# A change to a kernel

A Trainium2 kernel in Tile for eight cores. Each change is traced through the code before it is run; then its result is given, and at the end why.

## The inputs

From the reference program:

~~~python
kernel_name = 'mk_prb_d1_jaxref_r8_a74348'
~~~

The reference program's inputs, by name, type and shape, before any split over the cores:

~~~text
L0_attn_x: bfloat16 [8, 512, 128]
L0_attn_Wqkv: bfloat16 [384, 128]
L0_attn_bqkv: bfloat16 [384]
L0_attn_Wo: bfloat16 [128, 128]
L0_attn_bo: bfloat16 [128]
L0_ffn_Wqkv: bfloat16 [6, 128, 3072]
L0_ffn_q_scale: bfloat16 [6, 64]
L0_ffn_k_scale: bfloat16 [6, 64]
L0_ffn_Wo: bfloat16 [6, 1024, 128]
L0_ffn_ln_g: bfloat16 [6, 128]
L0_ffn_ln_b: bfloat16 [6, 128]
L0_ffn_W1: bfloat16 [6, 128, 682]
L0_ffn_b1: bfloat16 [6, 682]
L0_ffn_W2: bfloat16 [6, 341, 128]
L0_ffn_b2: bfloat16 [6, 128]
~~~

## The kernel

This version passes the check below. Parts that the changes do not touch are left out, as marked.

~~~python
import math
import numpy as np
import concourse.bass as bass
import concourse.tile as tile
from concourse import mybir
BF = mybir.dt.bfloat16
F32 = mybir.dt.float32
A = mybir.AluOpType
AF = mybir.ActivationFunctionType
NPBF = mybir.dt.np(BF)
DEPTH, NH, DH, S, D, NI = 6, 16, 64, 512, 128, 341
MB = [(0, 128), (128, 128), (256, 85)]
HT = 256
def input_shard_spec():
    return {"L0_attn_x": (("core_a", "core_b", "hbm"), None, None)}
def _tables():
    half = np.arange(0, DH, 2, dtype=np.float64)
    inv_freq = 1.0 / 10000.0 ** (half / DH)
    t = np.arange(S, dtype=np.float64)
    fr = t[:, None] * inv_freq[None, :]
    base = (half + 0.4 * DH) / (1.4 * DH)
    sc = base[None, :] ** ((t[:, None] - S // 2) / 16.0)
    cos, sin = np.cos(fr).T, np.sin(fr).T
    sc = sc.T
    tab = np.stack([cos * sc, sin * sc, cos / sc, sin / sc], 0)
    tab = np.concatenate([tab, tab, tab, tab], 1)
    return tab.astype(NPBF)
def _masks():
    p = np.arange(128)[:, None]
    i = np.arange(64)[None, :]
    m0 = np.where((p >= i) & (p <= i + 32), 0.0, -1e30)
    m1 = np.where((p >= i + 32) & (p <= i + 64), 0.0, -1e30)
    mf = np.where(p >= 32, m0, -1e30)
# ... lines 34 to 39 stand in the diff
    PS = bass.MemoryType.PSUM
    tabD = nc.inline_tensor(_tables(), name="rot_tables")
    maskD = nc.inline_tensor(_masks(), name="band_masks")
    identD = nc.inline_tensor(np.eye(128).astype(NPBF), name="ident_bf")
    identFD = nc.inline_tensor(np.eye(128).astype(np.float32), name="ident_f32")
    cenD = nc.inline_tensor((np.eye(128) - 1.0 / 128).astype(NPBF), name="center")
    e4 = np.zeros((128, 32), np.float32)
    for p in range(128):
        e4[p, p // 32::4] = 1.0
    e4D = nc.inline_tensor(e4.astype(NPBF), name="onehot_pair")
    bc = np.zeros((128, 4, 128), np.float32)
    for hg in range(4):
        for p in range(128):
            bc[32 * hg + p // 32, hg, p] = 1.0
    bcD = nc.inline_tensor(bc.astype(NPBF), name="onehot_bcast")
    oh = np.zeros((128, 4, 32), np.float32)
    for hg in range(4):
        oh[:, hg, hg::4] = 1.0
    ohD = nc.inline_tensor(oh.astype(NPBF), name="onehot_head")
    import contextlib
    st = contextlib.ExitStack()
    with st:
        cst = st.enter_context(tc.tile_pool(name="cst", bufs=1))
# ... lines 63 to 71 stand in the diff
        def act(*a, **k):
            return nc.scalar.activation(*a, **k)
# ... lines 74 to 80 stand in the diff
        ident = cst.tile([128, 128], BF, name="ident")
        nc.sync.dma_start(ident[:], identD[:, :])
        identF = cst.tile([128, 128], F32, name="identF")
        nc.sync.dma_start(identF[:], identFD[:, :])
        wqkv, wo, w1, w2 = [], [], [], []
        Wq, Wod, W1d, W2d = ins["L0_ffn_Wqkv"], ins["L0_ffn_Wo"], ins["L0_ffn_W1"], ins["L0_ffn_W2"]
        def load_layer(l, q=nc.sync):
            t = wp.tile([128, 3072], BF, name="wqkv_", tag="wqkv")
            for half in range(2):
                q.dma_start(t[:, 1024 * half:1024 * half + 1024].rearrange("p (h j) -> p h j", j=32),
                                  Wq[l][:, 0:2048].rearrange("p (h x j) -> p x h j", x=2, j=32)[:, half])
            q.dma_start(t[:, 2048:3072], Wq[l][:, 2048:3072])
            wqkv.append(t)
            t = wp.tile([128, 8, 128], BF, name="wo_", tag="wo")
            q.dma_start(t[:], Wod[l].rearrange("(p r) d -> r p d", r=128))
            wo.append(t)
            t = wp.tile([128, 682], BF, name="w1_", tag="w1")
            q.dma_start(t[:], W1d[l])
            w1.append(t)
            t = wp.tile([128, 3, 128], BF, name="w2_", tag="w2")
            q.dma_start(t[:, 0:2, :], W2d[l][0:256].rearrange("(m r) d -> r m d", r=128))
            q.dma_start(t[0:85, 2, :], W2d[l][256:341])
            w2.append(t)
        load_layer(0)
        tabs = cst.tile([128, 4, S], BF, name="tabs")
        nc.sync.dma_start(tabs[:], tabD[:, :, :].rearrange("k p t -> p k t"))
        vp = cst.tile([6, 13, 128], BF, name="vp")
        nc.vector.memset(vp[:], 0.0)
        qs, ks = ins["L0_ffn_q_scale"], ins["L0_ffn_k_scale"]
        for i, src in ((0, qs), (2, ks)):
            for half in range(2):
                nc.scalar.dma_start(vp[:, i + half, :].rearrange("l (g j) -> l g j", j=32),
                                    src[:, 32 * half:32 * half + 32].unsqueeze(1).to_broadcast([6, 4, 32]))
# ... lines 114 to 117 left out
        for m, (o, n) in enumerate(MB):
            nc.scalar.dma_start(vp[:, 7 + m, 0:n], b1[:, o:o + n])
            nc.scalar.dma_start(vp[:, 10 + m, 0:n], b1[:, NI + o:NI + o + n])
        masks = cst.tile([128, 2, 512], BF, name="masks")
        nc.sync.dma_start(masks[:], maskD[:, :, :].rearrange("k p t -> p k t"))
        e4t = cst.tile([128, 32], BF, name="e4t")
        nc.sync.dma_start(e4t[:], e4D[:, :])
        bct = cst.tile([128, 4, 128], BF, name="bct")
        nc.sync.dma_start(bct[:], bcD[:, :, :])
        oht = cst.tile([128, 4, 32], BF, name="oht")
        nc.sync.dma_start(oht[:], ohD[:, :, :])
        cen = cst.tile([128, 128], BF, name="cen")
        nc.sync.dma_start(cen[:], cenD[:, :])
        o128 = cst.tile([128, 128], BF, name="o128")
        nc.vector.memset(o128[:], 1.0 / 128)
        eps = cst.tile([128, 1], F32, name="eps")
        nc.vector.memset(eps[:], 1e-5)
        nb32 = cst.tile([128, 1], F32, name="nb32")
        nc.vector.memset(nb32[:], -32.0 * math.log(2.0))
        nb64 = cst.tile([128, 1], F32, name="nb64")
        nc.vector.memset(nb64[:], -64.0 * math.log(2.0))
        wm = cst.tile([128, 3, 128], BF, name="wm")
        nc.scalar.dma_start(wm[:], ins["L0_attn_Wqkv"][:, :].rearrange("(k p) d -> p k d", p=128))
        wom = cst.tile([128, 16, 32], BF, name="wom")
        nc.gpsimd.memset(wom[:], 0.0)
        nc.scalar.dma_start(wom[:, :, 0:8], ins["L0_attn_Wo"][:, :].rearrange("o (r e) -> o r e", e=8))
        bqk = cst.tile([128, 2, 16], BF, name="bqk")
        nc.gpsimd.memset(bqk[:], 0.0)
        bm = ins["L0_attn_bqkv"][:].rearrange("(r c) -> c r", c=24)
        for g in range(4):
            for i in range(2):
                with nc.allow_non_contiguous_dma(reason="small bias"):
                    nc.scalar.dma_start(bqk[32 * g:32 * g + 8, i, :], bm[8 * i:8 * i + 8, :])
        bv = cst.tile([128, 4, 8], BF, name="bv")
        bvs = ins["L0_attn_bqkv"][:].rearrange("(b g c) -> g b c", g=4, c=24)
        for g in range(4):
            nc.scalar.dma_start(bv[32 * g:32 * g + 32, :, :], bvs[g:g + 1, :, 16:24].to_broadcast([32, 4, 8]))
        bo = cst.tile([128, 1], BF, name="bo")
        nc.scalar.dma_start(bo[:], ins["L0_attn_bo"][:].unsqueeze(1))
        X = [cst.tile([128, S], F32, name=f"X{i}") for i in range(2)]
        xs = [cst.tile([128, S], BF, name=f"xs{i}") for i in range(2)]
# ... lines 159 to 165 stand in the diff
        for c in range(4):
            nc.vector.bn_stats(stt[:, c, :], xf[:, c, :])
            nc.vector.bn_aggr(mv[:, c, :], stt[:, c, :])
# ... lines 169 to 175 stand in the diff
            nc.tensor.transpose(pt[:, 0:128], xn[:, c, :], identF[:])
            nc.vector.tensor_copy(X[0][:, 128 * c:128 * c + 128], pt[:, 0:128])
        def shift_copy(Xt, xst, lo, hi):
            nc.vector.tensor_copy(xst[0:64, lo:hi], Xt[0:64, lo:hi])
            a = max(lo, 1)
            nc.vector.tensor_copy(xst[64:128, a:hi], Xt[64:128, a - 1:hi - 1])
        shift_copy(X[0], xs[0], 0, 256)
        shift_copy(X[0], xs[0], 256, 512)
        nc.vector.tensor_copy(xnT[:], X[0][:])
        pv_ = gen.tile([128, 13, 8], BF, name="pv_", tag="gen")
        for i in range(13):
            nc.tensor.transpose(pv_[:, i, 0:6], vp[:, i, :], ident[0:6, 0:6])
        vec = cst.tile([128, 13, 6], F32, name="vec")
        nc.vector.tensor_copy(vec[:], pv_[:, :, 0:6])
        lnb = cst.tile([128, 6], BF, name="lnb")
# ... lines 191 to 198 stand in the diff
                    nc.vector.tensor_scalar(t[:, 4 * k + half, :], tabs[:, 2 * k, :], vec[:, 2 * k + half, l:l + 1], None, A.mult)
                    nc.vector.tensor_scalar(t[:, 4 * k + 2 + half, :], tabs[:, 2 * k + 1, :], vec[:, 2 * k + half, l:l + 1],
                                            -1.0 if half else 1.0, A.mult, A.mult)
            rt.append(t)
            t = wp.tile([128, 682], BF, name="w1g_", tag="w1g")
            nc.vector.tensor_scalar(t[:], w1[l][:], vec[:, 4, l:l + 1], None, A.mult)
            w1g.append(t)
            pb = gen.tile([128, 6], F32, name="pb", tag="gen")
            for m, (o, n) in enumerate(MB):
                nc.tensor.matmul(pb[0:n, m:m + 1], lhsT=w1[l][:, o:o + n], rhs=lnb[:, l:l + 1], start=True, stop=True)
                nc.tensor.matmul(pb[0:n, 3 + m:4 + m], lhsT=w1[l][:, NI + o:NI + o + n], rhs=lnb[:, l:l + 1], start=True, stop=True)
            t = wp.tile([128, 6], F32, name="b1p_", tag="b1p")
            for m, (o, n) in enumerate(MB):
                nc.vector.tensor_tensor(t[0:n, m:6:3], pb[0:n, m:6:3], vec[0:n, 7 + m:13:3, l], A.add)
            b1p.append(t)
        K = [kp.tile([128, 2, 4, 32 + S], BF, name="K", tag="K") for i in range(2)]
        for t in K:
            nc.gpsimd.memset(t[:, :, :, 0:32], 0.0)
# ... lines 217 to 277 stand in the diff
                    else:
                        nc.gpsimd.dma_start(vs[0:32, :], vnat_prev[(l, c - 1)][96:128, :])
# ... lines 280 to 328 stand in the diff
                            for q in range(2):
                                for hh in range(2):
                                    pair = 2 * hg + q
                                    nc.tensor.matmul(po[64 * hh:64 * hh + 64, hg, q, :],
# ... lines 333 to 474 stand in the diff
            pt = gen.tile([128, 128], F32, name="ptf", tag="gen")
            nc.tensor.transpose(pt[:], attnT[:, 128 * c:128 * c + 128], identF[:])
            nc.vector.tensor_tensor(mine[:, c, :], pt[:], x_tok[:, c, :], A.add)
        every = kp.tile([128, 8, 512], BF, name="every", tag="K")
        with tc.collective(replica_groups=[list(range(8))], shared_outs=[every[:]], sems=1) as cc:
            (recv,) = cc.sems
            cc.remote_dma_broadcast_einops(every[:], mine[:].rearrange("p c d -> p (c d)"), remote_sem=recv, repeat="R p f -> S p R f")
            cc.wait_inc(recv, 16, acquire=[every[:]])
        nc.sync.dma_start(out.rearrange("b (c p) d -> p b c d", p=128), every[:].rearrange("p b (c d) -> p b c d", c=4))
~~~

## The check

Each version is built for the chip and then run in the instruction-level simulator with its race detector on. The run must end, and the outputs must be finite and agree with the reference within bounds. A version can fail by a data race, a semaphore race, a deadlock, NaN or inf, wrong values, a read of memory that it has not written, or a refusal by the build. The simulator fills memory that was never written with NaN and refuses most reads of bytes that still belong to an earlier tile. Tile gives a tile its slot at its first write; tiles of one tag take their slots in the order in which the code first writes them, while other ready work may be reordered; a deadlock over slots is found when the kernel is built.

## Change 1, to the kernel above

~~~diff
--- before.py
+++ after.py
@@ -34,6 +34,36 @@
     full = np.broadcast_to(np.stack([m0, m1], 1)[:, None], (128, 4, 2, 64))
     first = np.broadcast_to(np.stack([mf, m1], 1)[:, None], (128, 4, 2, 64))
     return np.stack([full, first], 0).reshape(2, 128, 512).astype(NPBF)
+class Op:
+    def __init__(self, eng, cost, deps=(), alloc=None, free=(), lat=0.0):
+        self.eng, self.cost, self.deps, self.alloc, self.free, self.lat = eng, cost, deps, alloc, free, lat
+        self.end = 0.0
+class Merger:
+    SYNC = 0.15
+    def __init__(self, caps):
+        self.eng = {}
+        self.slots = {k: [0.0] * n for k, n in caps.items()}
+    def start(self, op):
+        t = self.eng.get(op.eng, 0.0)
+        for d in op.deps:
+            t = max(t, d.end + self.SYNC)
+        if op.alloc:
+            pool, n = op.alloc
+            fr = sorted(self.slots[pool])
+            if len(fr) < n:
+                return None
+            t = max(t, fr[n - 1] + self.SYNC)
+        return t
+    def emit(self, op):
+        t = self.start(op)
+        if op.alloc:
+            pool, n = op.alloc
+            self.slots[pool] = sorted(self.slots[pool])[n:]
+        self.eng[op.eng] = t + op.cost
+        op.end = t + op.cost + op.lat
+        for d in op.free:
+            pool, n = d.alloc
+            self.slots[pool] += [op.end] * n
 def kernel(tc, ins, outs):
     nc = tc.nc
     out = outs[0]
@@ -63,9 +93,9 @@
         wp = st.enter_context(tc.tile_pool(name="wp", bufs=2))
         kp = st.enter_context(tc.tile_pool(name="kp", bufs=2))
         sb = st.enter_context(tc.tile_pool(name="sb", bufs=2))
-        sm = st.enter_context(tc.tile_pool(name="sm", bufs=2))
-        gen = st.enter_context(tc.tile_pool(name="gen", bufs=3, space=PS))
-        pss = st.enter_context(tc.tile_pool(name="pss", bufs=3, space=PS))
+        sm = st.enter_context(tc.tile_pool(name="sm", bufs=1))
+        gen = st.enter_context(tc.tile_pool(name="gen", bufs=4, space=PS))
+        pss = st.enter_context(tc.tile_pool(name="pss", bufs=2, space=PS))
         psm = st.enter_context(tc.tile_pool(name="psm", bufs=1, space=PS))
         small = psm.tile([128, 2, HT], F32, name="small")
         pnd = st.enter_context(tc.tile_pool(name="pnd", bufs=1, space=PS))
@@ -74,7 +104,7 @@
         def after(later, earlier):
             tc.add_manual_dep(later.ins, earlier.ins.name,
                               mybir.DependencyInfo(mybir.DependencyClass.NoSync, mybir.DependencyReason.DATA), reason="order")
-        drp = st.enter_context(tc.tile_pool(name="drp", bufs=4, space=bass.MemoryType.DRAM))
+        drp = st.enter_context(tc.tile_pool(name="drp", bufs=2, space=bass.MemoryType.DRAM))
         nc.scalar.preload_act_table_set("natural_log_exp_and_others")
         x_tok = cst.tile([128, 4, 128], BF, name="x_tok")
         nc.sync.dma_start(x_tok[:], ins["L0_attn_x"][0].rearrange("(c p) d -> p c d", p=128))
@@ -159,7 +189,7 @@
         xnT = cst.tile([128, S], BF, name="xnT")
         for t in xs:
             nc.vector.memset(t[64:128, 0:1], 0.0)
-        xf = sb.tile([128, 4, 128], F32, name="xf", tag="rd")
+        xf = sb.tile([128, 4, 128], F32, name="xf", tag="xf", bufs=1)
         nc.vector.tensor_copy(xf[:], x_tok[:])
         stt = sm.tile([128, 4, 6], F32, name="stt")
         mv = cst.tile([128, 4, 2], F32, name="mv")
@@ -169,7 +199,7 @@
         rs = cst.tile([128, 4], F32, name="rs")
         nc.scalar.activation(rs[:], mv[:, :, 1], AF.Ln, bias=eps[:])
         nc.scalar.activation(rs[:], rs[:], AF.Exp, scale=-0.5)
-        xn = sb.tile([128, 4, 128], F32, name="xn", tag="rd")
+        xn = sb.tile([128, 4, 128], F32, name="xn", tag="xf", bufs=1)
         for c in range(4):
             nc.vector.tensor_scalar(xn[:, c, :], xf[:, c, :], mv[:, c, 0:1], rs[:, c:c + 1], A.subtract, A.mult)
             pt = gen.tile([128, 512], F32, name="pt", tag="gen")
@@ -191,8 +221,6 @@
         nc.vector.tensor_copy(lnb[:], vec[:, 5, :])
         rt, w1g, b1p = [], [], []
         def prep_layer(l):
-            if l > 0:
-                load_layer(l, nc.gpsimd)
             t = wp.tile([128, 8, S], BF, name="rt_", tag="rt")
             for k in range(2):
                 for half in range(2):
@@ -217,61 +245,125 @@
         vnat_prev = {}
         def half_stream(hf):
             lo = HT * hf
+            T = lambda n: f"{n}{hf}"
+            dx0 = []
             for l in range(DEPTH):
-                W = wqkv[l]
                 xsl = xs[0]
                 Kt = K[l % 2]
+                Ks = Kt[:, :, :, 32 + lo:32 + lo + HT]
+                small_ = small[:, hf, :]
                 def table(k):
                     return rt[l][:, k:k + 2, lo:lo + HT].unsqueeze(2).to_broadcast([128, 2, 4, HT])
-                raws, rbs = [None, None], [None, None]
-                Ks = Kt[:, :, :, 32 + lo:32 + lo + HT]
-                qa = sb.tile([128, 2, 4, HT], BF, name="qa", tag="qa", bufs=2)
-                for kind in (1, 0):
-                    raw = sb.tile([128, 2, 4, HT], BF, name="raw", tag="raw", bufs=3)
-                    n2 = small[:, hf, :]
+                raw, rb, m2t = {}, {}, {}
+                evs = {0: [], 1: []}
+                def project(kind, j):
+                    if j == 0:
+                        raw[kind] = sb.tile([128, 2, 4, HT], BF, name="raw", tag=T("raw"), bufs=2)
+                    for half in range(2):
+                        p = Op("PE", 0.43, dx0, alloc=("gen", 1))
+                        yield p
+                        ps = gen.tile([128, 2, HT], F32, name="psqk", tag="gen")
+                        for i in range(2):
+                            col = 1024 * half + 512 * kind + 128 * (2 * j + i)
+                            nc.tensor.matmul(ps[:, i, :], lhsT=wqkv[l][:, col:col + 128], rhs=xsl[:, lo:lo + HT], start=True, stop=True)
+                        e = Op("ACT", 0.48, [p], free=[p])
+                        yield e
+                        act(raw[kind][:, half, 2 * j:2 * j + 2, :], ps[:], AF.Copy)
+                        evs[kind].append(e)
+                def square(kind, j, out):
+                    q = Op("DVE", 0.6, evs[kind][2 * j:2 * j + 2])
+                    yield q
+                    sq = sb.tile([128, 2, 2, HT], BF, name="sq", tag=T("sq"), bufs=2)
+                    nc.vector.tensor_tensor(sq[:], raw[kind][:, :, 2 * j:2 * j + 2, :], raw[kind][:, :, 2 * j:2 * j + 2, :], A.mult)
+                    n = Op("PE", 0.43, [q])
+                    yield n
+                    for half in range(2):
+                        for i in range(2):
+                            hg = 2 * j + i
+                            nc.tensor.matmul(small_[32 * hg:32 * hg + 32], lhsT=e4t[:], rhs=sq[:, half, i, :],
+                                             start=(half == 0), stop=(half == 1), tile_position=(0, 32 * hg), skip_group_check=True)
+                    out.append(n)
+                def norm(kind, deps, out):
+                    o1 = Op("DVE", 0.33, deps)
+                    yield o1
+                    n2s = sm.tile([128, HT], F32, name="n2s", tag=T("n2s"))
+                    nc.vector.tensor_scalar(n2s[:], small_, 1e-24, None, A.max)
+                    o2 = Op("ACT", 0.31 + 0.05 + 0.31, [o1])
+                    yield o2
+                    act(n2s[:], n2s[:], AF.Ln)
+                    rc = sm.tile([128, HT], BF, name="rc", tag=T("rc"))
+                    act(rc[:], n2s[:], AF.Exp, scale=-0.5)
+                    out += [o2, rc]
+                def spread(kind, o2, rc, out):
+                    rb[kind] = sb.tile([128, 4, HT], BF, name="rb", tag=T("rb"), bufs=2)
+                    ps_ = []
                     for j in range(2):
-                        for half in range(2):
-                            ps = gen.tile([128, 2, HT], F32, name="psqk", tag="gen")
-                            for i in range(2):
-                                col = 1024 * half + 512 * kind + 128 * (2 * j + i)
-                                nc.tensor.matmul(ps[:, i, :], lhsT=W[:, col:col + 128], rhs=xsl[:, lo:lo + HT], start=True, stop=True)
-                            act(raw[:, half, 2 * j:2 * j + 2, :], ps[:], AF.Copy)
-                        sq = sb.tile([128, 2, 2, HT], BF, name="sq", tag="sq", bufs=2)
-                        nc.vector.tensor_tensor(sq[:], raw[:, :, 2 * j:2 * j + 2, :], raw[:, :, 2 * j:2 * j + 2, :], A.mult)
-                        for half in range(2):
-                            for i in range(2):
-                                hg = 2 * j + i
-                                nc.tensor.matmul(n2[32 * hg:32 * hg + 32], lhsT=e4t[:], rhs=sq[:, half, i, :],
-                                                 start=(half == 0), stop=(half == 1), tile_position=(0, 32 * hg), skip_group_check=True)
-                    n2s = sm.tile([128, HT], F32, name="n2s")
-                    nc.vector.tensor_scalar(n2s[:], n2, 1e-24, None, A.max)
-                    act(n2s[:], n2s[:], AF.Ln)
-                    rc = sm.tile([128, HT], BF, name="rc")
-                    act(rc[:], n2s[:], AF.Exp, scale=-0.5)
-                    rb = sb.tile([128, 4, HT], BF, name="rb", tag="rb", bufs=3)
-                    for j in range(2):
+                        p = Op("PE", 0.43, [o2], alloc=("gen", 1))
+                        yield p
                         pb_ = gen.tile([128, 2, HT], F32, name="pb_", tag="gen")
                         for i in range(2):
                             nc.tensor.matmul(pb_[:, i, :], lhsT=bct[:, 2 * j + i, :], rhs=rc[:], start=True, stop=True)
-                        act(rb[:, 2 * j:2 * j + 2, :], pb_[:], AF.Copy)
-                    o = Ks if kind else qa[:]
-                    m2 = sb.tile([128, 2, 4, HT], BF, name="m2", tag="m2", bufs=2)
-                    nc.vector.tensor_tensor(o, raw[:], table(4 * kind), A.mult)
-                    nc.vector.tensor_tensor(m2[:], raw[:], table(4 * kind + 2), A.mult)
+                        ps_.append((p, pb_))
+                    for j, (p, pb_) in enumerate(ps_):
+                        e = Op("ACT", 0.48, [p], free=[p])
+                        yield e
+                        act(rb[kind][:, 2 * j:2 * j + 2, :], pb_[:], AF.Copy)
+                        out.append(e)
+                qa = None
+                def rot_mul(kind, o):
+                    r = Op("DVE", 1.13, evs[kind])
+                    yield r
+                    nc.vector.tensor_tensor(o, raw[kind][:], table(4 * kind), A.mult)
+                    r = Op("DVE", 1.13)
+                    yield r
+                    m2t[kind] = sb.tile([128, 2, 4, HT], BF, name="m2", tag=T("m2"), bufs=1)
+                    nc.vector.tensor_tensor(m2t[kind][:], raw[kind][:], table(4 * kind + 2), A.mult)
+                def rot_add(kind, o):
+                    r = Op("DVE", 1.2)
+                    yield r
                     for half in range(2):
-                        nc.vector.tensor_tensor(o[:, half], o[:, half], m2[:, 1 - half], A.add)
-                    nc.vector.tensor_tensor(o, o, rb[:].unsqueeze(1).to_broadcast([128, 2, 4, HT]), A.mult)
-                    yield
-                vns, vss = [], []
+                        nc.vector.tensor_tensor(o[:, half], o[:, half], m2t[kind][:, 1 - half], A.add)
+                def rot_norm(kind, o, deps, out):
+                    r = Op("DVE", 1.13, deps)
+                    yield r
+                    nc.vector.tensor_tensor(o, o, rb[kind][:].unsqueeze(1).to_broadcast([128, 2, 4, HT]), A.mult)
+                    out.append(r)
+                n2k, nk, n2q, nq, rbk, rbq, Kd, Qd = [], [], [], [], [], [], [], []
+                yield from project(1, 0)
+                yield from project(1, 1)
+                yield from square(1, 0, n2k)
+                yield from square(1, 1, n2k)
+                yield from norm(1, n2k, nk)
+                yield from project(0, 0)
+                yield from rot_mul(1, Ks)
+                yield from spread(1, nk[0], nk[1], rbk)
+                yield from project(0, 1)
+                yield from square(0, 0, n2q)
+                yield from square(0, 1, n2q)
+                yield from norm(0, n2q, nq)
+                yield from rot_add(1, Ks)
+                yield from rot_norm(1, Ks, rbk, Kd)
+                yield from spread(0, nq[0], nq[1], rbq)
+                qa = sb.tile([128, 2, 4, HT], BF, name="qa", tag=T("qa"), bufs=1)
+                yield from rot_mul(0, qa[:])
+                vns, vss, vd = [], [], []
                 for cc in range(HT // 128):
                     c = lo // 128 + cc
-                    vn = sb.tile([128, 1024], BF, name="vn", tag="vn", bufs=4)
+                    vn = sb.tile([128, 1024], BF, name="vn", tag=T("vn"), bufs=3)
+                    es = []
                     for j in range(2):
+                        p = Op("PE", 0.43, dx0, alloc=("gen", 1))
+                        yield p
                         pv = gen.tile([128, 512], F32, name="psv", tag="gen")
                         nc.tensor.matmul(pv[:], lhsT=xsl[:, 128 * c:128 * c + 128],
-                                         rhs=W[:, 2048 + 512 * j:2560 + 512 * j], start=True, stop=True)
+                                         rhs=wqkv[l][:, 2048 + 512 * j:2560 + 512 * j], start=True, stop=True)
+                        e = Op("ACT", 0.48, [p], free=[p])
+                        yield e
                         act(vn[:, 512 * j:512 * j + 512], pv[:], AF.Copy)
-                    vs = sb.tile([128, 1024], BF, name="vs", tag="vs", bufs=3)
+                        es.append(e)
+                    d = Op("POOL", 2.0, es, lat=2.0)
+                    yield d
+                    vs = sb.tile([128, 1024], BF, name="vs", tag=T("vs"), bufs=2)
                     nc.gpsimd.dma_start(vs[32:128, :], vn[0:96, :])
                     if c == 0:
                         nc.gpsimd.memset(vs[0:32, :], 0.0)
@@ -280,49 +372,68 @@
                     vnat_prev[(l, c)] = vn
                     vns.append(vn)
                     vss.append(vs)
-                yield
-                att = sb.tile([128, 8, HT], BF, name="att", tag="att", bufs=2)
-                pT = sb.tile([128, 2, 4, 4, 2, 64], BF, name="pT", tag="pT", bufs=2)
-                dn = small[:, hf, :]
+                    vd.append(d)
+                yield from rot_add(0, qa[:])
+                yield from rot_norm(0, qa[:], rbq, Qd)
+                pT = sb.tile([128, 2, 4, 4, 2, 64], BF, name="pT", tag=T("m2"), bufs=1)
+                ex = []
                 for cc in range(2):
                     c = lo // 128 + cc
                     for gp in range(2):
+                        gs = (2 * gp, 2 * gp + 1)
+                        m = Op("PE", 0.86, alloc=("ss", 2))
+                        yield m
                         sss = {}
-                        for g in (2 * gp, 2 * gp + 1):
+                        for g in gs:
                             ss = pss.tile([128, 4, 2, 64], F32, name="ss", tag="ss")
                             nc.tensor.matmul(ss[:].rearrange("p a b t -> p (a b t)"), lhsT=ident[:],
                                              rhs=masks[:, 1 if c == 0 else 0, :], start=True, stop=False, skip_group_check=True)
                             sss[g] = ss
+                        q = Op("PE", 0.95, Qd + Kd)
+                        yield q
                         for hg in range(4):
                             for j in range(2):
                                 k0 = 128 * c + 32 * j
                                 q0 = 128 * cc + 64 * j
                                 for half in range(2):
-                                    for g in sss:
+                                    for g in gs:
                                         nc.tensor.matmul(sss[g][:, hg, j, :], lhsT=Kt[32 * g:32 * g + 32, half, hg, k0:k0 + 128],
                                                          rhs=qa[32 * g:32 * g + 32, half, hg, q0:q0 + 64],
                                                          start=False, stop=(half == 1), tile_position=(32 * g, 0), skip_group_check=True)
-                        for g in sss:
+                        e = Op("ACT", 0.96, [q], free=[m])
+                        yield e
+                        for g in gs:
                             act(pT[:, cc, g], sss[g][:], AF.Exp, scale=8.0)
-                    yield
+                        ex.append(e)
+                n = Op("PE", 0.86, ex)
+                yield n
                 for hg in range(4):
                     for g in range(4):
                         cg = 64 * (g % 2) + 32 * (g // 2)
-                        nc.tensor.matmul(dn[cg:cg + 32].rearrange("p (c t) -> p c t", c=2), lhsT=oht[:, hg, :], rhs=pT[:, :, g, hg].rearrange("p c j t -> p c (j t)"),
+                        nc.tensor.matmul(small_[cg:cg + 32].rearrange("p (c t) -> p c t", c=2), lhsT=oht[:, hg, :], rhs=pT[:, :, g, hg].rearrange("p c j t -> p c (j t)"),
                                          start=(hg == 0), stop=(hg == 3), tile_position=(0, cg), skip_group_check=True)
-                dl = sm.tile([128, HT], F32, name="dl")
-                act(dl[:], dn, AF.Ln, scale=2.0 ** -32)
-                dx = sm.tile([128, HT], BF, name="dx")
+                a_ = Op("ACT", 0.26 + 0.05 + 0.4, [n])
+                yield a_
+                dl = sm.tile([128, HT], F32, name="dl", tag=T("dl"))
+                act(dl[:], small_, AF.Ln, scale=2.0 ** -32)
+                dx = sm.tile([128, HT], BF, name="dx", tag=T("dx"))
                 act(dx[:], dl[:], AF.Exp, scale=-1.0, bias=nb32[:])
-                dd = drp.tile([128, HT], BF, name="dd")
+                w = Op("SP", 0.55, [a_], lat=2.0)
+                yield w
+                dd = drp.tile([128, HT], BF, name="dd", tag=T("dd"))
                 nc.sync.dma_start(dd[:, :], dx[:])
-                rd = sb.tile([128, 2, 4, HT], BF, name="rd", tag="rd", bufs=2)
+                r = Op("SP", 1.1, [w], lat=2.0)
+                yield r
+                rd = sb.tile([128, 2, 4, HT], BF, name="rd", tag=T("qa"), bufs=1)
                 for hh in range(2):
                     src = dd[64 * hh:64 * hh + 64, :].rearrange("(o q x) t -> o q (x t)", o=1, q=2)[:, :, 0:4 * HT]
                     nc.sync.dma_start(rd[64 * hh:64 * hh + 64].rearrange("p q a t -> p q (a t)"), src.to_broadcast([64, 2, 4 * HT]))
-                yield
+                att = sb.tile([128, 8, HT], BF, name="att", tag=T("raw"), bufs=2)
+                ad = []
                 for cc in range(HT // 128):
                     for j in range(2):
+                        p = Op("PE", 0.48, [r, vd[cc]], alloc=("ss", 1))
+                        yield p
                         po = pss.tile([128, 4, 2, 64], F32, name="po", tag="ss")
                         vt = vns[cc] if j else vss[cc]
                         for hg in range(4):
@@ -333,142 +444,265 @@
                                                      lhsT=vt[:, 128 * pair + 64 * hh:128 * pair + 64 * hh + 64],
                                                      rhs=pT[:, cc, 2 * q + hh, hg, j, :],
                                                      start=True, stop=True, tile_position=(0, 64 * hh), skip_group_check=True)
+                        e = Op("DVE", 0.6, [p], free=[p])
+                        yield e
                         t0 = 128 * cc + 64 * j
                         nc.vector.tensor_tensor(att[:, :, t0:t0 + 64].rearrange("p (a q) t -> p q a t", q=2),
                                                 po[:].rearrange("p a q t -> p q a t"), rd[:, :, :, t0:t0 + 64], A.mult)
-                yield
+                        ad.append(e)
+                pwo = Op("PE", 1.7, ad, alloc=("gen", 1))
+                yield pwo
                 pw = gen.tile([128, HT], F32, name="pw", tag="gen")
                 for pair in range(8):
                     nc.tensor.matmul(pw[:], lhsT=wo[l][:, pair, :], rhs=att[:, pair, :], start=(pair == 0), stop=(pair == 7))
                 Xa, Xb = X[0], X[1]
+                x1 = Op("DVE", 0.75, [pwo], free=[pwo])
+                yield x1
                 nc.vector.tensor_tensor(Xb[:, lo:lo + HT], pw[:], Xa[:, lo:lo + HT], A.add)
                 xf_ = xs[1]
                 shift_copy(Xb, xf_, lo, lo + HT)
+                plo = Op("PE", 0.22, [x1], alloc=("gen", 1))
+                yield plo
                 pl = gen.tile([128, 2, HT], F32, name="pl", tag="gen")
                 nc.tensor.matmul(pl[:, 0, :], lhsT=cen[:], rhs=xf_[:, lo:lo + HT], start=True, stop=True)
-                sq2 = sm.tile([128, HT], BF, name="sq2")
+                o = Op("ACT", 0.27, [plo])
+                yield o
+                sq2 = sm.tile([128, HT], BF, name="sq2", tag=T("sq2"))
                 act(sq2[:], pl[:, 0, :], AF.Square)
+                o = Op("PE", 0.22, [o])
+                yield o
                 nc.tensor.matmul(pl[:, 1, :], lhsT=o128[:], rhs=sq2[:], start=True, stop=True)
-                lv = sm.tile([128, HT], F32, name="lv")
+                o = Op("ACT", 0.7, [o])
+                yield o
+                lv = sm.tile([128, HT], F32, name="lv", tag=T("lv"))
                 act(lv[:], pl[:, 1, :], AF.Ln, bias=eps[:])
-                rv = lv
-                act(rv[:], lv[:], AF.Exp, scale=-0.5)
-                xh = sm.tile([128, HT], BF, name="xh")
-                nc.vector.tensor_tensor(xh[:], pl[:, 0, :], rv[:], A.mult)
-                yield
-                hT = sb.tile([128, 3, HT], BF, name="hT", tag="hT", bufs=2)
+                act(lv[:], lv[:], AF.Exp, scale=-0.5)
+                o = Op("DVE", 0.33, [o], free=[plo])
+                yield o
+                xh = sm.tile([128, HT], BF, name="xh", tag=T("xh"))
+                nc.vector.tensor_tensor(xh[:], pl[:, 0, :], lv[:], A.mult)
+                po_ = Op("PE", 1.28, [o], alloc=("gen", 3))
+                yield po_
+                hT = sb.tile([128, 3, HT], BF, name="hT", tag=T("hT"), bufs=1)
                 ph = [gen.tile([128, 2, HT], F32, name="ph", tag="gen") for _ in range(3)]
                 gate = [ph[0][:, 0, :], ph[0][:, 1, :], ph[1][:, 0, :]]
                 val = [ph[2][:, 0, :], ph[2][:, 1, :], ph[1][:, 1, :]]
                 for base, dst in ((NI, gate), (0, val)):
-                    for m, (o, n) in enumerate(MB):
-                        nc.tensor.matmul(dst[m][0:n], lhsT=w1g[l][:, base + o:base + o + n], rhs=xh[:], start=True, stop=True)
-                for m, (o, n) in enumerate(MB):
-                    gl = sm.tile([128, HT], BF, name="gl", bufs=3)
-                    gi_ = act(gl[0:n, :], gate[m][0:n], AF.Gelu, bias=b1p[l][0:n, 3 + m:4 + m])
-                    nc.vector.scalar_tensor_tensor(hT[0:n, m, :], val[m][0:n], b1p[l][0:n, m:m + 1], gl[0:n, :], A.add, A.mult)
-                pre = nc.scalar.preload_act_table_set("natural_log_exp_and_others")
-                after(pre, gi_)
+                    for m, (o_, n) in enumerate(MB):
+                        nc.tensor.matmul(dst[m][0:n], lhsT=w1g[l][:, base + o_:base + o_ + n], rhs=xh[:], start=True, stop=True)
+                g_ = Op("ACT", 1.28 + 1.1, [po_], lat=0.0)
+                yield g_
+                gls = []
+                for m, (o_, n) in enumerate(MB):
+                    gl = sm.tile([128, HT], BF, name="gl", tag=T("gl"), bufs=3)
+                    act(gl[0:n, :], gate[m][0:n], AF.Gelu, bias=b1p[l][0:n, 3 + m:4 + m])
+                    gls.append(gl)
+                pre = Op("ACT", 1.28)
+                yield pre
+                nc.scalar.preload_act_table_set("natural_log_exp_and_others")
+                o = Op("DVE", 1.2, [g_], free=[po_])
+                yield o
+                for m, (o_, n) in enumerate(MB):
+                    nc.vector.scalar_tensor_tensor(hT[0:n, m, :], val[m][0:n], b1p[l][0:n, m:m + 1], gls[m][0:n, :], A.add, A.mult)
+                p2o = Op("PE", 0.64, [o], alloc=("gen", 1))
+                yield p2o
                 p2 = gen.tile([128, HT], F32, name="p2", tag="gen")
-                for m, (o, n) in enumerate(MB):
+                for m, (o_, n) in enumerate(MB):
                     nc.tensor.matmul(p2[:], lhsT=w2[l][0:n, m, :], rhs=hT[0:n, m, :], start=(m == 0), stop=(m == 2))
+                o = Op("DVE", 0.8, [p2o], free=[p2o])
+                yield o
                 nc.vector.scalar_tensor_tensor(Xa[:, lo:lo + HT], p2[:], vec[:, 6, l:l + 1], Xb[:, lo:lo + HT], A.add, A.add)
                 if l < DEPTH - 1:
                     shift_copy(Xa, xs[0], lo, lo + HT)
-                yield
+                dx0 = [o]
         attnT = cst.tile([128, S], F32, name="attnT")
         def main_attn():
             wT = cst.tile([128, 16, 24], BF, name="wT")
             for k in range(3):
-                pt = gen.tile([128, 128], BF, name="ptb", tag="gen")
+                p = Op("PE", 0.11, alloc=("ss", 1))
+                yield p
+                pt = pss.tile([128, 128], BF, name="ptb", tag="ss")
                 nc.tensor.transpose(pt[:], wm[:, k, :], ident[:])
+                yield Op("DVE", 0.2, [p], free=[p])
                 nc.vector.tensor_copy(wT[:].rearrange("p r c -> p (r c)")[:, 128 * k:128 * k + 128], pt[:])
-            wqp = sb.tile([128, 2, 16, 32], BF, name="wqp", tag="vs", bufs=3)
+            wqp = cst.tile([128, 2, 16, 32], BF, name="wqp")
             nc.gpsimd.memset(wqp[:], 0.0)
+            yield Op("DVE", 0.4)
             for i in range(2):
                 nc.vector.tensor_copy(wqp[:, i, :, 0:8], wT[:, :, 8 * i:8 * i + 8])
             xv = xnT[:].rearrange("p (a g t) -> p g a t", g=4, t=32)
             qk = [cst.tile([128, 4, 16, 32], BF, name=f"qkm{i}") for i in range(2)]
             for i in range(2):
                 for r8 in range(4):
+                    p = Op("PE", 0.5, alloc=("ss", 1))
+                    yield p
                     ps = pss.tile([128, 4, 128], F32, name="pmq", tag="ss")
                     for r in range(4):
                         for g in range(4):
                             nc.tensor.matmul(ps[32 * g:32 * g + 32, r, :], lhsT=wqp[:, i, 4 * r8 + r, :], rhs=xv[:, g],
                                              start=True, stop=True, tile_position=(0, 32 * g), skip_group_check=True)
+                    yield Op("DVE", 0.6, [p], free=[p])
                     nc.vector.tensor_tensor(qk[i][:, :, 4 * r8:4 * r8 + 4, :].rearrange("p a r t -> p r a t"),
                                             ps[:].rearrange("p r (a t) -> p r a t", t=32),
                                             bqk[:, i, 4 * r8:4 * r8 + 4].unsqueeze(2).unsqueeze(3).to_broadcast([128, 4, 4, 32]), A.add)
             vm = cst.tile([128, 16, 4, 32], BF, name="vm")
             nc.gpsimd.memset(vm[:], 0.0)
+            p = Op("PE", 1.8, alloc=("ss", 1))
+            yield p
             ps = pss.tile([128, 16, 4, 8], F32, name="pmv", tag="ss")
             for h in range(16):
                 for rho in range(4):
                     nc.tensor.matmul(ps[32 * rho:32 * rho + 32, h], lhsT=xnT[:, 32 * h:32 * h + 32],
                                      rhs=wT[:, rho:16:4, 16:24], start=True, stop=True, tile_position=(0, 32 * rho), skip_group_check=True)
+            yield Op("DVE", 0.6, [p], free=[p])
             nc.vector.tensor_tensor(vm[:, :, :, 0:8], ps[:], bv[:].unsqueeze(1).to_broadcast([128, 16, 4, 8]), A.add)
             ones32 = cst.tile([128, 32], BF, name="ones32")
-            nc.vector.memset(ones32[:], 1.0)
+            nc.gpsimd.memset(ones32[:], 1.0)
             woT = cst.tile([128, 16, 128], BF, name="woT")
             for r4 in range(4):
+                p = Op("PE", 0.5, alloc=("ss", 1))
+                yield p
                 pt = pss.tile([128, 4, 128], F32, name="pmw", tag="ss")
                 for r in range(4):
                     for g in range(4):
                         nc.tensor.matmul(pt[32 * g:32 * g + 32, r, :], lhsT=wom[:, 4 * r4 + r, :], rhs=ident[:],
                                          start=True, stop=True, tile_position=(0, 32 * g), skip_group_check=True)
+                yield Op("DVE", 0.6, [p], free=[p])
                 nc.vector.tensor_copy(woT[:, 4 * r4:4 * r4 + 4, :], pt[:])
             bof = cst.tile([128, 1], F32, name="bof")
             nc.vector.tensor_copy(bof[:], bo[:])
             vals = cst.tile([128, 4, 16, 32], BF, name="vals")
-            yield
             vflat = vals[:].rearrange("p a r t -> p a (r t)")
+            nd_done = []
             for a in range(4):
                 for qh in range(2):
                     nd = pnd.tile([128, 2, 256], F32, name="nd", tag="nd")
+                    lastn = None
+                    pend = []
+                    def numden():
+                        g, h, b2, e, pe = pend.pop(0)
+                        n = Op("PE", 0.86, [e])
+                        yield n
+                        for j in range(2):
+                            b = 2 * b2 + j
+                            nc.tensor.matmul(nd[32 * g:32 * g + 32, 0, :], lhsT=vm[:, h, b, :], rhs=pe[:, j, :], start=(b == 0), stop=False,
+                                             tile_position=(0, 32 * g), skip_group_check=True)
+                            nc.tensor.matmul(nd[32 * g:32 * g + 32, 1, :], lhsT=ones32[:], rhs=pe[:, j, :], start=False, stop=(b == 3),
+                                             tile_position=(0, 32 * g), skip_group_check=True)
+                        return n
                     for g in range(4):
                         h = 4 * a + g
                         qv = qk[0][32 * g:32 * g + 32, a, 8 * qh:8 * qh + 8, :].rearrange("p r t -> p (r t)")
                         for b2 in range(2):
+                            p = Op("PE", 0.43, alloc=("ss", 1))
+                            yield p
                             s_ = pss.tile([128, 2, 256], F32, name="pms", tag="ss")
                             for j in range(2):
                                 b = 2 * b2 + j
                                 nc.tensor.matmul(s_[:, j, :], lhsT=qk[1][32 * g:32 * g + 32, a, 4 * b:4 * b + 4, :].rearrange("p r t -> p (r t)"),
                                                  rhs=qv, start=True, stop=True, tile_position=(32 * g, 0))
+                            e = Op("ACT", 0.48, [p], free=[p])
+                            yield e
                             pe = sb.tile([128, 2, 256], BF, name="pe", tag="pe", bufs=3)
                             act(pe[:], s_[:], AF.Exp, scale=1.0 / math.sqrt(8.0))
-                            for j in range(2):
-                                b = 2 * b2 + j
-                                nc.tensor.matmul(nd[32 * g:32 * g + 32, 0, :], lhsT=vm[:, h, b, :], rhs=pe[:, j, :], start=(b == 0), stop=False,
-                                                 tile_position=(0, 32 * g), skip_group_check=True)
-                                nc.tensor.matmul(nd[32 * g:32 * g + 32, 1, :], lhsT=ones32[:], rhs=pe[:, j, :], start=False, stop=(b == 3),
-                                                 tile_position=(0, 32 * g), skip_group_check=True)
-                            yield
+                            pend.append((g, h, b2, e, pe))
+                            if len(pend) > 1:
+                                lastn = yield from numden()
+                    while pend:
+                        lastn = yield from numden()
+                    o = Op("ACT", 0.75, [lastn])
+                    yield o
                     l_ = sm.tile([128, 256], F32, name="l_", bufs=1)
                     act(l_[:], nd[:, 1, :], AF.Ln, scale=2.0 ** -64)
                     act(l_[:], l_[:], AF.Exp, scale=-1.0, bias=nb64[:])
+                    yield Op("DVE", 0.33, [o])
                     nc.vector.tensor_tensor(vflat[:, a, 256 * qh:256 * qh + 256], nd[:, 0, :], l_[:], A.mult)
             for g in range(4):
+                p = Op("PE", 0.9)
+                yield p
                 pg = pnd.tile([128, 4, 32], F32, name="pg", tag="nd")
                 for r in range(16):
                     nc.tensor.matmul(pg[:], lhsT=woT[32 * g:32 * g + 32, r, :], rhs=vals[32 * g:32 * g + 32, :, r, :],
                                      start=(r == 0), stop=(r == 15), tile_position=(32 * g, 0))
+                yield Op("DVE", 0.2, [p])
                 nc.vector.tensor_scalar(attnT[:].rearrange("p (a g t) -> p g a t", g=4, t=32)[:, g], pg[:], bof[:], None, A.add)
-        NSTEP = 9
+        def prep_stream():
+            for l in range(1, DEPTH):
+                d = Op("POOL", 8.0, lat=4.0)
+                yield d
+                load_layer(l, nc.gpsimd)
+                t = wp.tile([128, 8, S], BF, name="rt_", tag="rt")
+                for k in range(2):
+                    for half in range(2):
+                        yield Op("DVE", 0.54)
+                        nc.vector.tensor_scalar(t[:, 4 * k + half, :], tabs[:, 2 * k, :], vec[:, 2 * k + half, l:l + 1], None, A.mult)
+                        nc.vector.tensor_scalar(t[:, 4 * k + 2 + half, :], tabs[:, 2 * k + 1, :], vec[:, 2 * k + half, l:l + 1],
+                                                -1.0 if half else 1.0, A.mult, A.mult)
+                rt.append(t)
+                yield Op("DVE", 0.31, [d])
+                t = wp.tile([128, 682], BF, name="w1g_", tag="w1g")
+                nc.vector.tensor_scalar(t[:], w1[l][:], vec[:, 4, l:l + 1], None, A.mult)
+                w1g.append(t)
+                p = Op("PE", 0.5, [d], alloc=("gen", 1))
+                yield p
+                pb = gen.tile([128, 6], F32, name="pb", tag="gen")
+                for m, (o, n) in enumerate(MB):
+                    nc.tensor.matmul(pb[0:n, m:m + 1], lhsT=w1[l][:, o:o + n], rhs=lnb[:, l:l + 1], start=True, stop=True)
+                    nc.tensor.matmul(pb[0:n, 3 + m:4 + m], lhsT=w1[l][:, NI + o:NI + o + n], rhs=lnb[:, l:l + 1], start=True, stop=True)
+                yield Op("DVE", 0.3, [p], free=[p])
+                t = wp.tile([128, 6], F32, name="b1p_", tag="b1p")
+                for m, (o, n) in enumerate(MB):
+                    nc.vector.tensor_tensor(t[0:n, m:6:3], pb[0:n, m:6:3], vec[0:n, 7 + m:13:3, l], A.add)
+                b1p.append(t)
         prep_layer(0)
-        sa, sb_, sm_ = half_stream(0), half_stream(1), main_attn()
-        LAG = 4
-        if True:
-            for i in range(NSTEP * DEPTH + LAG):
-                if i % NSTEP == NSTEP // 2 and i // NSTEP + 1 < DEPTH:
-                    prep_layer(i // NSTEP + 1)
-                next(sa, None)
-                if i >= LAG:
-                    next(sb_, None)
-                if i >= 3:
-                    next(sm_, None)
-            for s_ in (sa, sb_, sm_):
-                for _ in s_:
-                    pass
+        mg = Merger({"gen": 4, "ss": 2})
+        streams = {"A": half_stream(0), "B": half_stream(1), "M": main_attn(), "P": prep_stream()}
+        NL = 91
+        LAGN = NL // 2
+        NM = 249
+        cnt = {k: 0 for k in streams}
+        pend = {}
+        held = {k: 0 for k in streams}
+        def allowed(k):
+            n = cnt[k]
+            if held[k]:
+                return True
+            bdone = "B" not in streams
+            if k == "A":
+                if n % NL == 0 and n > 0 and len(b1p) <= n // NL:
+                    return False
+                return bdone or n + 12 < cnt["B"] + NL
+            if k == "B":
+                return "A" not in streams or n + LAGN <= cnt["A"]
+            if k == "M":
+                return "A" not in streams or n * NL * (DEPTH - 1) <= cnt["A"] * NM
+            return bdone or cnt["B"] >= NL * (len(b1p) - 1)
+        with tc.manual_schedule():
+            for k in list(streams):
+                if k == "P":
+                    pend[k] = next(streams[k])
+                else:
+                    pend[k] = next(streams[k])
+            while streams:
+                best = None
+                for k in streams:
+                    if not allowed(k):
+                        continue
+                    t = mg.start(pend[k])
+                    if t is None:
+                        continue
+                    t += {"A": 0.0, "B": 0.0, "M": 0.3, "P": 0.6}[k]
+                    if best is None or t < best[0]:
+                        best = (t, k)
+                assert best is not None, (cnt, {k: (v.eng, v.alloc) for k, v in pend.items()}, mg.slots)
+                k = best[1]
+                mg.emit(pend[k])
+                held[k] += (1 if pend[k].alloc else 0) - len(pend[k].free)
+                cnt[k] += 1
+                try:
+                    pend[k] = next(streams[k])
+                except StopIteration:
+                    del streams[k], pend[k]
         mine = cst.tile([128, 4, 128], BF, name="mine")
         nc.vector.tensor_tensor(attnT[:], attnT[:], X[0][:], A.add)
         for c in range(4):
~~~

### Trace

1. Hunks in order.
- `Op`, `Merger`: host-side timing model, choosing the emission order.
- Pools: `sm` bufs 2 to 1, `gen` 3 to 4, `pss` 3 to 2; `drp` 4 to 2.
- `xf` and `xn` move from tag `"rd"` (bufs 2 in `sb`) to tag `"xf"`, `bufs=1`.
- `prep_layer` loses its `load_layer` call, which moves to `prep_stream`.
- `half_stream`: tags become per stream through `T(...)`. `att` goes to tag `raw`, `pT` to tag `m2`, `rd` to tag `qa`; yields carry `Op`s.
- `main_attn`: transposes `ptb` move to `pss`, `wqp` moves to `cst`, the `ones32` memset moves to gpsimd, and num/den matmuls trail by one exp.
- The driver becomes a merger loop under `tc.manual_schedule()`.

2. PSUM banks: gen 4 + pss 2 + small 1 + nd 1 = 8, the whole of PSUM. The largest tiles (`psqk`, `ss`, `pmv`, `nd`) are 2048 bytes, one bank each. This fits.

3. SBUF space by tag. Before, `sb` had raw 12288, sq 4096, rb 6144, m2 8192, qa 8192, vn 8192, vs 6144, att 8192, pT 16384, rd 8192, hT 3072, pe 3072 = 92160 bytes. After, each stream has raw 8192, sq 4096, rb 4096, m2/pT 8192, qa/rd 4096, vn 6144, vs 4096, hT 1536 = 40448. Twice that is 80896; with xf 2048 and pe 3072 it is 86016. `sm` goes from 12992 to 14432 (2 × 6656, plus stt 96 and l_ 1024), and `cst` gains 2048 for `wqp`. The net change is -6144 + 1440 + 2048 = -2656 bytes, so space shrinks.

4. Tag `"xf"`. The lines are `xf = sb.tile([128, 4, 128], F32, name="xf", tag="xf", bufs=1)` and `xn = sb.tile([128, 4, 128], F32, name="xn", tag="xf", bufs=1)`. One tag shares its `bufs` slots, here one slot. `xf` gets it at `nc.vector.tensor_copy(xf[:], x_tok[:])`, and `bn_stats(stt[:, c, :], xf[:, c, :])` reads it for c = 0..3. Can `xn` get the slot when it is first written?

5. The first write of `xn` is trip c=0 of `nc.vector.tensor_scalar(xn[:, c, :], xf[:, c, :], mv[:, c, 0:1], rs[:, c:c + 1], A.subtract, A.mult)`. The same instruction reads `xf[:, 0, :]`. Trips 1, 2 and 3 read `xf[:, 1..3, :]` afterwards.
A tile's slot is released only after all its accessors, so the release of `xf` waits for the c=3 `tensor_scalar`, and already for the c=0 one. The c=0 instruction needs a slot for `xn`, and the only one of the tag belongs to `xf`. The c=0 instruction therefore waits on a release that waits on the c=0 instruction.
Under the old tag `"rd"` with two slots, `xf` held one and `xn` took the other, so the cycle is new. It is not a matter of order: no reordering lets the c=0 instruction run before its own output has a place.

6. Could another printed line open the cycle? `xf` is never copied elsewhere, `xn` is not an alias of `xf` but a separate `tile()` call, and `bufs=1` stands on both, overriding the pool's 2. No other tile in the printed lines has this tag. The cycle stands, in the prologue, before `manual_schedule` begins.

7. Merger counts. Per layer, `half_stream` yields: project 16, square 8, norm 4, spread 8, rot_mul 4, rot_add 2, rot_norm 2 (44); V 10 (54); scores 12 (66); n, a_, w, r 4 (70); po 8 (78); pwo, x1, plo and four more 7 (85); po_, g_, pre, o, p2o, o 6 (91). `NL = 91` agrees.
Can the gates stall? At the start A may run while n + 12 < 0 + 91, and B starts when A reaches 45. A at 91 needs `len(b1p) > 1`, and P may run at once because `cnt["B"] >= 0`. For layer 2, P needs B at 91; A waits at 182, which lets B run to 137. The gates open.

8. Merged tags inside one stream. `raw` has two slots: K takes slot 0, Q slot 1, and `att` takes slot 0 after `rot_mul(1)`. The next K takes slot 1 after `rot_mul(0)`, and the next Q takes slot 0 after the `pw` matmuls. `m2` has one slot: K's is last read in `rot_add(1)`, Q's is written after that, and `pT` is written after `rot_add(0)`. `rd` follows `qa` after the scores. In each case the new tile's first write does not read the old tile, unlike in step 5.

9. Across streams. B's `vs` reads `vnat_prev[(l, 1)]`, written by A. B's op 48 requires A at 93, past A's op 53, so the key exists. A reuses that slot (three slots of `vn0`) only in layer l+2, far beyond its lead of fewer than 79 ops. For X column 255, A rewrites `X[1]` at op 170 of the first pair of layers, which needs B > 91, after B's read at op 79.

10. Shared bank `small`. The Trainium skill's PSUM page says a first matmul clears the written-bits of the whole bank in the quadrants it writes. A and B each finish their `start`/`stop` pairs inside one emitted block, and cleared bits leave data in place, so a finished sum survives if the manual schedule keeps code order. In `numden`, the b=0 start clears the quadrant and the denominator matmul with `start=False` then overwrites, as intended. `pe` has three slots and at most two are live.

11. Weighing. The stream rewrite holds together in the places followed: counts, gates, slot rotations and banks. The prologue does not. One slot is shared by the source and the destination of the same instruction, on every schedule and independent of data. The forecast is a slot deadlock on tag `"xf"`, reported while the kernel is built, before any simulation.

Verdict before the run: it deadlocks (chance of passing: 4 in 100).

### Result

The version deadlocked.

~~~text
concourse.bass_interp.DeadlockException: Deadlock detected!
Tile every_6488 (needed by I-6490, InstRemoteDMABroadcastHostgenTriggerAnt from kernel.py::713) is waiting for a slot of tag 'K' of pool 'kp' (bufs=2); all of that tag's slots are held by K_261, K_262.
Tile xn_221 (needed by I-222, InstTensorScalarPtr from kernel.py::204) is waiting for a slot of tag 'xf' of pool 'sb' (bufs=1); all of that tag's slots are held by xf_206.
If the tiles on a line above must be live at the same time, raise bufs= for their tag or give some of them another tag.
Core 0, ins I-224, InstMatmult from kernel.py::206 deadlocked waiting for instruction I-222, InstTensorScalarPtr from kernel.py::204 to complete in instruction I-224
Core 0, ins I-225, InstTensorCopy from kernel.py::207 deadlocked waiting for instruction I-224, InstMatmult from kernel.py::206 to complete in instruction I-225
Core 0, ins I-228, InstMatmult from kernel.py::206 deadlocked waiting for instruction I-226, InstTensorScalarPtr from kernel.py::204 to complete in instruction I-228
Core 0, ins I-228, InstMatmult from kernel.py::206 deadlocked waiting for instruction I-224, InstMatmult from kernel.py::206 to start in instruction I-228
Core 0, ins I-229, InstTensorCopy from kernel.py::207 deadlocked waiting for instruction I-228, InstMatmult from kernel.py::206 to complete in instruction I-229
Core 0, ins I-232, InstMatmult from kernel.py::206 deadlocked waiting for instruction I-228, InstMatmult from kernel.py::206 to start in instruction I-232
Core 0, ins I-233, InstTensorCopy from kernel.py::207 deadlocked waiting for instruction I-228, InstM
~~~

## Trying a fix

Step 5 found this fault: `xn_221`, needed by I-222, waits for the only `xf` slot, held by `xf_206`. A repair can let both tiles live together; a separate tag for `xn` does so. `every_6488` waiting on `K_261`, `K_262` is likely downstream. The message is cut.

~~~diff
--- before.py
+++ after.py
@@ -200,5 +200,5 @@
         nc.scalar.activation(rs[:], mv[:, :, 1], AF.Ln, bias=eps[:])
         nc.scalar.activation(rs[:], rs[:], AF.Exp, scale=-0.5)
-        xn = sb.tile([128, 4, 128], F32, name="xn", tag="xf", bufs=1)
+        xn = sb.tile([128, 4, 128], F32, name="xn", tag="xn", bufs=1)
         for c in range(4):
             nc.vector.tensor_scalar(xn[:, c, :], xf[:, c, :], mv[:, c, 0:1], rs[:, c:c + 1], A.subtract, A.mult)
~~~

With its own slot, `xn` no longer waits for the release of `xf`, so all four `tensor_scalar` trips can run. The new tag costs 2048 bytes per partition; against the net change of -2656 in step 3 the total is still 608 bytes below the passing version. The larger risk is a fault in the merged streams that the prologue deadlock hid. Their slot rotations, gates and shared bank hold on recounting, so a pass is likely. Chance of passing: 83 in 100.

The patched version passed the check.

The run confirms that the cycle on tag `xf` was the fault and that the streams behind it pass the check; the patched version was not run on a chip. The patch cures the fault for the check. It keeps the move off tag `"rd"` and adds no order, but gives up 2048 bytes per partition and the single slot shared by `xf` and `xn`. Setting `bufs=2` on both lines would be another place to mend.

## Why change 1 failed

The deciding rule comes from Tile: a tile's slot is released only after all its accessors, so an instruction cannot both read a tile and wait for that tile's slot to hold its output. Before the change both tiles had tag `"rd"`, with two slots from pool `sb`, and that second slot protected these lines.

On a chip. The build stops while the instructions are being ordered, so no program exists and nothing reaches a chip.

The trace in hindsight. The forecast was right, by the real cause. Step 5 decided it, with step 4 supplying the single slot.

Step 9 is false in its counts. "B's op 48 requires A at 93, past A's op 53" puts 44 operations before V. `rot_add(0)` and `rot_norm(0)` come after V, so 42 precede it. Counted from 0, B's Pool operation is 46, it requires A at 91, and A's is 51. The conclusion stands.

Also in step 9, "which needs B > 91" is false: `held` waives the gate at operation 170, and the last gated one, 169, needs B above 90. For the same reason "its lead of fewer than 79 ops" is false: a gated operation may start at a lead of 78, and `held` waives the gate for up to four operations after it (81 to 84), so the lead can reach 83. The reuse in layer l+2 is still far beyond that.

The failing run also shows that the driver loop ended without a stall at its gates, because the message names `every_6488`, which the code reaches only after that loop. The line about tag `K` was a consequence of the first cycle: it went away although the patch touches nothing of that tag. The instructions of the streams and the shared banks were first put to the check in the patched version, which has the same lines there and passes.

To carry over. When a change lowers `bufs` or moves tiles to a new tag, check whether the first write of a later tile of that tag reads an earlier one, or must come before any use of it. If so, those two tiles need separate slots.
